# A change to a kernel

A Trainium2 kernel in raw Bass. Each change is traced through the code before it is run; then its result is given, and at the end why.

## The inputs

From the reference program:

~~~python
kernel_name = 'mk_lm_tower_d1_tok_ids256_r4_f20e33'
~~~

The reference program's inputs, by name, type and shape:

~~~text
x: int32 [4, 512]
L0_tok_emb: float32 [50257, 64]
L0_tok_W: float32 [64, 64, 9]
L0_tok_b: float32 [64]
L0_attn_W: float32 [64, 64]
L0_attn_a: float32 [128, 1]
L0_ffn_gate_w: float32 [64, 16]
L0_ffn_gate_b: float32 [16]
L0_ffn_w1: float32 [16, 64, 128]
L0_ffn_b1: float32 [16, 128]
L0_ffn_w2: float32 [16, 128, 64]
L0_ffn_b2: float32 [16, 64]
L0_ffn_gamma: float32 [64]
L0_ffn_beta: float32 [64]
~~~

## The kernel

This version passes the check below. Parts that the changes do not touch are left out, as marked.

~~~python
import concourse.bass as bass
# ... lines 2 to 17 stand in the diff
    FULL = WIN // PARTS
    REST = WIN - FULL * PARTS
    EDGE = 4 * HALF
    BIAS_ROW = REST + EDGE
    LAST = BIAS_ROW + 1
    NH = H + 2
    GROW = 32
    ALPHA, EPS = 0.01, 1e-5
    UP_SLOTS = 2
    HIDDEN_PAIRS = 2
# ... lines 28 to 30 left out
    with ctx:
        def sb(name, shape, dt=f32):
            return ctx.enter_context(nc.sbuf_tensor(name, shape, dt))
        def sem(name):
            return ctx.enter_context(nc.semaphore(name))
        ident = sb("ident", [PARTS, PARTS])
# ... lines 37 to 39 left out
        spread_no = sb("spread_no", [2 * GROW, PAIRS, PARTS])
        spread = sb("spread", [2 * GROW, PAIRS, PARTS], f32r)
        id_cols = sb("id_cols", [PARTS, BATCHES * TILES], i32)
        window_at = sb("window_at", [PARTS, BATCHES * TILES], i32)
        window_now = sb("window_now", [PARTS, TILES], i32)
        id_bc = sb("id_bc", [REST + EDGE, BATCHES * SEQ], i32)
        edge_no = sb("edge_no", [REST + EDGE, 1])
# ... lines 47 to 78 stand in the diff
        conv_out = sb("conv_out", [PARTS, SEQ // 2])
        h0 = sb("h0", [PARTS, TILES, H])
# ... lines 81 to 115 left out
        hidden = sb("hidden", [F, 2 * HIDDEN_PAIRS, SEQ])
# ... lines 117 to 125 left out
        bank = [ctx.enter_context(nc.psum_tensor(f"bank{n}", [PARTS, 512], f32)) for n in range(8)]
        ps_a, ps_b, ps_small, ps_wide = bank[0], bank[1], bank[2], bank[7]
        ps_up = bank[3:5]
        ps_down, ps_bc = bank[5], bank[6]
        turn_bank = (ps_b, ps_a)
        turned_h = ps_small[:, 256:512].rearrange("p (t a h) -> p a t h", t=2, a=2)
# ... lines 132 to 140 stand in the diff
        setup_chain = sem("setup_chain")
        edge_rows_ps, edge_rows_sb, edge_diff_sb, edge_ps, conv_w_made = [
            sem(n) for n in ("edge_rows_ps", "edge_rows_sb", "edge_diff_sb", "edge_ps", "conv_w_made")]
# ... lines 144 to 149 stand in the diff
        h0_saved, z1_made, z1_t_ps, z1_hi_made, z1_t_made, f2_ps, f1_ps, h_ps = [
            sem(n) for n in ("h0_saved", "z1_made", "z1_t_ps", "z1_hi_made", "z1_t_made", "f2_ps", "f1_ps",
                             "h_ps")]
        s_min_made, s_max_made, f2_diff_made, exp_a_made, exp_b_made, exp_r_made, exp_v_made = [
            sem(n) for n in ("s_min_made", "s_max_made", "f2_diff_made", "exp_a_made", "exp_b_made",
                             "exp_r_made", "exp_v_made")]
        probs_made, hv_made, att_done, att_made, att_neg_made, att_exp_made, h1_made, h1_beta_made = [
            sem(n) for n in ("probs_made", "hv_made", "att_done", "att_made", "att_neg_made", "att_exp_made", "h1_made",
# ... lines 158 to 163 left out
        rstd_made = [sem(f"rstd_made{n}") for n in range(3)]
        gates_t_ps, gates_hi_made, gates_t_made, z2_kept_made, conv_out_made, turned_ps = [
# ... lines 166 to 169 left out
        logits_made, spread_made = sem("logits_made"), sem("spread_made")
        front_chain, norm_chain, ffn_chain = sem("front_chain"), sem("norm_chain"), sem("ffn_chain")
# ... lines 172 to 174 left out
        def over_h(t, n=H):
            return t.unsqueeze(2).to_broadcast([PARTS, TILES, n])
        @block.sync
# ... lines 178 to 194 stand in the diff
                sp.dma_start(out[bass.ds(b, 1), :, :].rearrange("a (p q) h -> p (a q h)", q=TILES),
                             y_out[:, :, :].rearrange("p q h -> p (q h)")).then_inc(out_stored, 16)
            sp.wait_ge(out_stored, 16 * BATCHES + 1)
        @block.gpsimd
        def _(pool):
            pool.memset(ident[:, :], 0.0).then_inc(ident_made, 1)
            pool.memset(minus_half[:, :], -0.5).then_inc(const_made, 1)
# ... lines 202 to 225 stand in the diff
            def inverse_deviation(n, b):
                pool.wait_ge(var_made[n], b + 1)
                pool.tensor_tensor(ln[n]["rstd"][:, :], ln[n]["var"][:, :], minus_half[:, :], ALU.pow).then_inc(rstd_made[n], 1)
            def add_pair(b, pair):
                pool.wait_ge(scaled_made, b * PAIRS + pair + 1 + BC_SLOTS)
                now = scaled[:, pair % SUM_SLOTS, :]
                if pair == 1:
                    pool.wait_ge(fold_ps, b + 1)
                    pool.tensor_tensor(moe[:, :], scaled[:, 0, :], now, ALU.add).then_inc(moe_added, 1)
                else:
                    pool.wait_ge(moe_added, b * ADDS + pair)
                    pool.tensor_tensor(moe[:, :], moe[:, :], now, ALU.add).then_inc(moe_added, 1)
            def add_beta(b):
                pool.wait_ge(h1_made, b + 1)
                pool.tensor_tensor(tiles(h1_beta, b), h1[:, :, :],
                                   beta_bc[:, :].unsqueeze(1).to_broadcast([PARTS, TILES, H]), ALU.add).then_inc(h1_beta_made, 1)
            def iteration(front, ffn, ahead, gather_more):
                if ffn is not None:
                    for pair in range(1, 4):
                        add_pair(ffn, pair)
                if front is not None:
                    inverse_deviation(1, front)
                    add_beta(front)
                if gather_more:
                    gather_next(ahead, range(0, TILES // 2))
                if ffn is not None:
                    add_pair(ffn, 4)
                if gather_more:
                    gather_next(ahead, range(TILES // 2, TILES))
                if ffn is not None:
                    add_pair(ffn, 5)
                if ahead is not None:
                    inverse_deviation(0, ahead)
                if ffn is not None:
                    add_pair(ffn, 6)
# ... lines 261 to 274 stand in the diff
            iteration(BATCHES - 1, BATCHES - 2, None, False)
# ... lines 276 to 303 stand in the diff
            def copy_last_rows(b):
                act.wait_ge(win_t_ps, b * TILES + TILES)
                act.activation(win_t_last[0:REST, :], ps_wide[0:REST, :], ACT.Copy).then_inc(win_t_rest, 1)
# ... lines 307 to 314 stand in the diff
                act.activation(z1_t[0:H, :], ps_a[0:H, :], ACT.Copy).then_inc(z1_hi_made, 1)
            def exps(b):
# ... lines 317 to 320 left out
                act.activation(hv[:, :, H:H + 1], f2_diff[:, :].unsqueeze(2), ACT.Exp, scale=ALPHA).then_inc(exp_v_made, 1)
# ... lines 322 to 342 left out
            def copy_gates(b, pair):
                act.wait_ge(bc_ps, b * PAIRS + pair + 1)
                act.wait_ge(scaled_made, b * PAIRS + pair + 1)
                act.activation(gate_bc[:, pair % BC_SLOTS, :], ps_bc[:, :], ACT.Copy).then_inc(bc_made, 1)
# ... lines 347 to 351 left out
                copy_gates(b, pair)
            def turn_windows(b):
# ... lines 354 to 360 stand in the diff
                step(ffn, 0)
                if front is not None:
                    round_z1(front)
# ... lines 364 to 377 stand in the diff
                    save_h0(ahead)
                step(ffn, 6)
                if front is not None:
                    round_z2(front)
                step(ffn, 7)
                if front is not None:
# ... lines 384 to 396 stand in the diff
            iteration(None, BATCHES - 1, None)
        @block.tensor
        def _(pe):
            def split_matmul(dst, lhs, lhs_lo, rhs, rhs_lo):
                nc.tensor.matmul(dst, lhs, rhs, start=True, stop=False)
                return nc.tensor.matmul(dst, lhs_lo, rhs_lo, start=False, stop=True)
# ... lines 403 to 440 stand in the diff
                            windows = win_t[:, 2 * a:2 * a + 2, c, :]
                        else:
                            windows = win_t_last[0:LAST, a * SEQ // 2:(a + 1) * SEQ // 2]
                        last = nc.tensor.matmul(ps_small[a * H:(a + 1) * H, 0:SEQ // 2], w, windows,
                                                start=(c == 0), stop=(c == FULL))
                last.then_inc(conv_ps, 1)
            def turn_convolution(b):
                pe.wait_ge(conv_out_made, b + 1)
                for t in range(2):
                    last = nc.tensor.transpose(ps_small[:, SEQ // 2 + t * PARTS:SEQ // 2 + (t + 1) * PARTS],
                                               conv_out[:, t * PARTS:(t + 1) * PARTS], ident[:, :])
                last.then_inc(turned_ps, 1)
            def turn_z1(b):
                pe.wait_ge(ident_made, 2)
                pe.wait_ge(z1_made, b + 1)
                for q in range(TILES):
                    last = nc.tensor.transpose(ps_a[0:H, q * PARTS:(q + 1) * PARTS], z1[:, q, :], ident[:, :])
                last.then_inc(z1_t_ps, 1)
            def project(b):
# ... lines 460 to 463 left out
                for q in range(TILES):
                    cols = slice(q * PARTS, (q + 1) * PARTS)
                    last = split_matmul(small_nh[:, q, :], z1_t[:, cols], z1_t[0:H, cols], wh_hi[:, :], wh_lo[:, :])
# ... lines 467 to 503 left out
            def down(b, pair):
# ... lines 505 to 509 left out
                for a in range(2):
                    e = 2 * pair + a
                    last = nc.tensor.matmul(ps_down[a * H:(a + 1) * H, :], w2_sb[:, e, :], hidden[:, e % (2 * HIDDEN_PAIRS), :],
# ... lines 513 to 521 left out
            def fold_experts(b):
                pe.wait_ge(moe_added, b * ADDS + ADDS + 1)
# ... lines 524 to 530 stand in the diff
                step(ffn, 0)
                if front is not None:
                    turn_z1(front)
                step(ffn, 1)
                if front is not None:
                    project(front)
                step(ffn, 2)
# ... lines 538 to 547 stand in the diff
                    turn_convolution(ahead)
                step(ffn, 6)
                if front is not None:
                    turn_z2(front)
                step(ffn, 7)
                if front is not None:
# ... lines 554 to 572 stand in the diff
            iteration(BATCHES - 1, BATCHES - 2, None)
            iteration(None, BATCHES - 1, None)
        @block.vector
        def _(dve):
            done = [0]
            def linked(ins):
                done[0] += 1
                ins.then_inc(setup_chain, 1)
                dve.wait_ge(setup_chain, done[0])
            dve.wait_ge(ids_in, 16)
            linked(nc.vector.tensor_scalar(window_at[:, :], id_cols[:, :], float(HALF), 0.0, ALU.subtract, ALU.max))
# ... lines 584 to 622 stand in the diff
                count[chain] = count.get(chain, 0) + 1
# ... lines 624 to 631 left out
            def normalise(n, b, src, linker):
                t = ln[n]
                for q in range(TILES):
                    last = nc.vector.bn_stats(t["stats"][:, q, :], src[:, q, :])
# ... lines 636 to 638 left out
                for q in range(TILES):
                    last = nc.vector.bn_aggr(t["moments"][:, q, :], t["stats"][:, q, :])
                linker(last, b)
                nc.vector.tensor_scalar(t["var"][:, :].unsqueeze(2), t["moments"][:, :, 1:2], EPS, None, ALU.add).then_inc(var_made[n], 1)
            def scale(n, b, dst, src):
                dve.wait_ge(rstd_made[n], b + 1)
                for q in range(TILES):
                    last = nc.vector.tensor_scalar(dst[:, q, :], src[:, q, :], ln[n]["moments"][:, q, 0:1],
                                                   ln[n]["rstd"][:, q:q + 1], ALU.subtract, ALU.mult)
                return last
# ... lines 649 to 656 stand in the diff
                dve.wait_ge(h0_saved, b + 1)
# ... lines 658 to 660 left out
            def split_z1(b):
                dve.wait_ge(z1_hi_made, b + 1)
                nc.vector.tensor_tensor(z1_t[H:2 * H, :], ps_a[0:H, :], z1_t[0:H, :].bitcast(f32), ALU.subtract).then_inc(z1_t_made, 1)
# ... lines 664 to 681 left out
            def finish_attention(b):
# ... lines 683 to 691 left out
                nc.vector.scalar_tensor_tensor(h1[:, :, :], att_exp[:, :, :], -1.0, att_res[:, :, :], ALU.add, ALU.add).then_inc(h1_made, 1)
                dve.wait_ge(h1_made, b + 1)
# ... lines 694 to 696 left out
            def split_z2(b):
                dve.wait_ge(z2_hi_made, b + 1)
                nc.vector.tensor_tensor(z2_t[H:2 * H, :], ps_b[0:H, :], z2_t[0:H, :].bitcast(f32), ALU.subtract).then_inc(z2_t_made, 1)
            def choose_experts(b):
                dve.wait_ge(logits_ps, b + 1)
                nc.vector.tensor_tensor(logits[:, :, :], ps_wide[:, 0:TILES * E].rearrange("p (q e) -> p q e", q=TILES),
                                        gate_bias[:, :].unsqueeze(1).to_broadcast([PARTS, TILES, E]), ALU.add).then_inc(logits_made, 1)
                dve.wait_ge(windows_known, 2)
                dve.wait_ge(logits_made, b + 1)
                for q in range(TILES):
                    last = nc.vector.max(top[:, q, :], logits[:, q, :])
                f_link(last, b)
                nc.vector.tensor_tensor(gap[:, :].unsqueeze(2), top[:, :, 1:2], top[:, :, 0:1], ALU.subtract).then_inc(gap_made, 1)
                for q in range(TILES):
                    last = nc.vector.max_index(top_at[:, q, :], top[:, q, :], logits[:, q, :])
# ... lines 712 to 733 left out
            def finish_ffn(b):
                dve.wait_ge(fold_ps, b + 2)
                dve.wait_ge(z2_kept_made, b + 1)
                nc.vector.tensor_tensor(y[:, :, :], folded, tiles(z2_kept, b), ALU.add).then_inc(y_made, 1)
                dve.wait_ge(y_made, b + 2)
                normalise(2, b, y, e_link)
            def write_y(b):
                dve.wait_ge(out_stored, 16 * b + 1)
                e_link(scale(2, b, y_norm, y), b)
                e_link(nc.vector.tensor_tensor(y_gam[:, :, :], y_norm[:, :, :],
# ... lines 744 to 754 stand in the diff
                if front is not None:
                    split_z1(front)
                scale_pair(ffn, 1)
                if front is not None:
                    scores(front)
# ... lines 760 to 769 stand in the diff
                scale_pair(ffn, 4)
                scale_pair(ffn, 5)
                if ahead is not None:
                    norm_h0(ahead)
                scale_pair(ffn, 6)
                if front is not None:
                    split_z2(front)
                scale_pair(ffn, 7)
                if front is not None:
                    choose_experts(front)
                if ffn is not None:
                    finish_ffn(ffn)
                if ahead is not None:
                    make_z1(ahead)
                if ffn is not None:
                    write_y(ffn)
                for chain, links, here in ((front_chain, FRONT_LINKS, front), (norm_chain, NORM_LINKS, ahead),
# ... lines 787 to 802 stand in the diff
            iteration(None, BATCHES - 1, None)
def kernel(x, L0_tok_emb, L0_tok_W, L0_tok_b, L0_attn_W, L0_attn_a, L0_ffn_gate_w, L0_ffn_gate_b, L0_ffn_w1,
           L0_ffn_b1, L0_ffn_w2, L0_ffn_b2, L0_ffn_gamma, L0_ffn_beta):
# ... lines 806 to 809 left out
    batches, seq = x.shape
    tiles = seq // PARTS
# ... lines 812 to 841 stand in the diff
~~~

## The check

Each version is built for the chip and then run in the instruction-level simulator with its race detector on. The run must end, and the outputs must be finite and agree with the reference within bounds. A version can fail by a data race, a semaphore race, a deadlock, NaN or inf, wrong values, a read of memory that it has not written, or a refusal by the build. The simulator fills memory that was never written with NaN and refuses most reads of bytes that still belong to an earlier tile.

## Change 1, to the kernel above

~~~diff
--- before.py
+++ after.py
@@ -2,16 +2,15 @@
 from concourse import mybir
 from contextlib import ExitStack
 PARTS = 128
-def tower(nc, ids, id_row, emb, conv_rows, conv_taps, conv_b, att_w, att_wt, att_a,
-          gate_w, gate_b, w1, b1, w2, b2, gamma, beta, out):
+def tower(nc, ids, id_row, emb, conv_chunks, turned_small, dup_small, rows_bc, w1_dup, ffn_cols, experts, out):
     f32, f32r, i32, u32 = mybir.dt.float32, mybir.dt.float32r, mybir.dt.int32, mybir.dt.uint32
     ALU, ACT, AX = mybir.AluOpType, mybir.ActivationFunctionType, mybir.AxisListType.X
     VOCAB, H = emb.shape
-    TAPS = conv_taps.shape[1]
+    TAPS = turned_small.shape[1] // H - 2
     HALF = TAPS // 2
     BATCHES, SEQ, _ = out.shape
     TILES = SEQ // PARTS
-    E, F = b1.shape[1], b1.shape[0]
+    E, F = experts, ffn_cols.shape[0]
     PAIRS = E // 2
     ADDS = PAIRS - 1
     WIN = TAPS * H
@@ -47,32 +46,33 @@
         edge_high = sb("edge_high", [REST + EDGE, 1])
         edge_id = sb("edge_id", [REST + EDGE, 1])
         NV = TAPS + 2 * HALF
-        edge_rows = sb("edge_rows", [2 * NV, H])
+        edge_rows = sb("edge_rows", [2 * TAPS, H])
         edge_rows_t = sb("edge_rows_t", [H, 2 * NV])
         edge_diff = sb("edge_diff", [H, TAPS, EDGE])
-        taps = sb("taps", [H, TAPS, H])
-        conv_w = sb("conv_w", [PARTS, FULL, H])
-        conv_w_last = sb("conv_w_last", [LAST, H])
-        att_wt_dup = sb("att_wt_dup", [H, 2, H])
-        a_cols = sb("a_cols", [H, 2])
+        conv_w = sb("conv_w", [PARTS, FULL + 1, H])
+        conv_w_last = conv_w[:, FULL, :]
+        turned_raw = sb("turned_raw", [H, 2 + (2 + TAPS) * H])
+        a_cols = turned_raw[:, 0:2]
+        att_wt_dup = turned_raw[:, 2:2 + 2 * H]
+        taps = turned_raw[:, 2 + 2 * H:].rearrange("h (k o) -> h k o", k=TAPS)
         a_rep = sb("a_rep", [H, 2 + 2 * PARTS])
-        wh_raw = sb("wh_raw", [PARTS, NH])
+        dup_raw = sb("dup_raw", [PARTS, E + NH])
+        gate_raw, wh_raw = dup_raw[:, 0:E], dup_raw[:, E:E + NH]
         wh_hi = sb("wh_hi", [PARTS, NH], f32r)
         wh_lo = sb("wh_lo", [H, NH], f32r)
         wf_hi = sb("wf_hi", [PARTS, 2, PARTS], f32r)
         wf_lo = sb("wf_lo", [H, 2, PARTS], f32r)
-        gate_raw = sb("gate_raw", [PARTS, E])
         gate_hi = sb("gate_hi", [PARTS, E], f32r)
         gate_lo = sb("gate_lo", [H, E], f32r)
-        gate_bias = sb("gate_bias", [PARTS, E])
+        rows_raw = sb("rows_raw", [PARTS, E + 2 * H])
+        gate_bias, gamma_bc, beta_bc = rows_raw[:, 0:E], rows_raw[:, E:E + H], rows_raw[:, E + H:]
         w1_raw = sb("w1_raw", [PARTS, E * F])
         w1_hi = sb("w1_hi", [PARTS, E * F], f32r)
         w1_lo = sb("w1_lo", [H, E * F], f32r)
-        b1_cols = sb("b1_cols", [F, E])
-        w2_sb = sb("w2_sb", [F, E, H])
-        b2_cols = sb("b2_cols", [PARTS, PAIRS])
-        gamma_bc = sb("gamma_bc", [PARTS, H])
-        beta_bc = sb("beta_bc", [PARTS, H])
+        ffn_raw = sb("ffn_raw", [PARTS, E + PAIRS + E * H])
+        b1_cols, b2_cols = ffn_raw[:, 0:E], ffn_raw[:, E:E + PAIRS]
+        w2_sb = ffn_raw[:, E + PAIRS:].rearrange("f (e h) -> f e h", e=E)
+        win_first = sb("win_first", [PARTS, TILES, WIN])
         win = sb("win", [PARTS, TILES, WIN])
         win_t = sb("win_t", [PARTS, TILES, FULL, PARTS])
         win_t_last = sb("win_t_last", [96, SEQ])
@@ -132,9 +132,8 @@
         small_nh = ps_small[:, 0:TILES * NH].rearrange("p (q h) -> p q h", q=TILES)
         att_ps = ps_a[:, 0:TILES * (H + 1)].rearrange("p (q h) -> p q h", q=TILES)
         folded = ps_down[:, 0:TILES * H].rearrange("p (q h) -> p q h", q=TILES)
-        ids_in, rows_in, edge_in, conv_in, att_in, gate_in, w1_in, ffn_in, norm_in = [
-            sem(n) for n in ("ids_in", "rows_in", "edge_in", "conv_in", "att_in", "gate_in", "w1_in",
-                             "ffn_in", "norm_in")]
+        ids_in, rows_in, edge_in, conv_in, turned_in, dup_in, bc_in, w1_in, ffn_in = [
+            sem(n) for n in ("ids_in", "rows_in", "edge_in", "conv_in", "turned_in", "dup_in", "bc_in", "w1_in", "ffn_in")]
         const_made, ident_made, windows_known, edge_known = [
             sem(n) for n in ("const_made", "ident_made", "windows_known", "edge_known")]
         window_copied = sem("window_copied")
@@ -144,6 +143,7 @@
         a_rep_made, wa_ps, wa_hi_made, wa_made, gate_hi_made, gate_made, w1_hi_made, w1_made = [
             sem(n) for n in ("a_rep_made", "wa_ps", "wa_hi_made", "wa_made", "gate_hi_made", "gate_made",
                              "w1_hi_made", "w1_made")]
+        gathered_first = [sem(f"gathered_first{q}") for q in range(TILES)]
         gathered = [sem(f"gathered{q}") for q in range(TILES)]
         win_t_ps, win_t_act, win_t_dve, win_t_rest, edge_hot, conv_ps = [
             sem(n) for n in ("win_t_ps", "win_t_act", "win_t_dve", "win_t_rest", "edge_hot", "conv_ps")]
@@ -178,17 +178,9 @@
         def _(sp):
             sp.dma_start(id_cols[:, :], ids).then_inc(ids_in, 16)
             sp.dma_start(id_bc[REST:REST + EDGE, :], id_row.to_broadcast([EDGE, BATCHES * SEQ])).then_inc(rows_in, 16)
-            sp.dma_start(taps[:, :, :], conv_taps).then_inc(edge_in, 16)
-            sp.dma_start(conv_w[:, :, :], conv_rows[0:FULL * PARTS, :].rearrange("(c p) o -> p c o", p=PARTS)).then_inc(conv_in, 16)
-            sp.dma_start(conv_w_last[0:REST, :], conv_rows[FULL * PARTS:WIN, :]).then_inc(conv_in, 16)
-            sp.dma_start(conv_w_last[BIAS_ROW:LAST, :], conv_b).then_inc(conv_in, 16)
-            sp.dma_start(w1_raw[0:H, :], w1).then_inc(w1_in, 16)
-            sp.dma_start(w1_raw[H:2 * H, :], w1).then_inc(w1_in, 16)
-            sp.dma_start(w2_sb[:, :, :], w2).then_inc(ffn_in, 16)
-            sp.dma_start(b1_cols[:, :], b1).then_inc(ffn_in, 16)
-            sp.dma_start(b2_cols[:, :], b2).then_inc(ffn_in, 16)
-            sp.dma_start(beta_bc[:, :], beta.to_broadcast([PARTS, H])).then_inc(norm_in, 16)
-            sp.dma_start(gamma_bc[:, :], gamma.to_broadcast([PARTS, H])).then_inc(norm_in, 16)
+            sp.dma_start(conv_w[:, :, :].rearrange("p c o -> p (c o)"), conv_chunks).then_inc(conv_in, 16)
+            sp.dma_start(rows_raw[:, :], rows_bc.to_broadcast([PARTS, E + 2 * H])).then_inc(bc_in, 16)
+            sp.dma_start(w1_raw[:, :], w1_dup).then_inc(w1_in, 16)
             sp.sem_inc(out_stored, 1)
             with sp.Fori(0, BATCHES) as b:
                 sp.wait_ge(out_made, b + 1)
@@ -202,24 +194,20 @@
             pool.wait_ge(ident_made, 1)
             pool.affine_select(out=ident[:, :], in_=ident[:, :], compare_op=ALU.not_equal, fill=1.0, base=0,
                                pattern=[[-1, PARTS]], channel_multiplier=1).then_inc(ident_made, 1)
-            pool.wait_ge(ident_made, 2)
-            pool.iota(spread_no[0:GROW, :, :], pattern=[[2, PAIRS], [1, 2], [0, H]], base=0, channel_multiplier=-1,
-                      allow_small_or_imprecise_dtypes=True).then_inc(const_made, 1)
-            pool.iota(spread_no[GROW:2 * GROW, :, :], pattern=[[2, PAIRS], [1, 2], [0, H]], base=0, channel_multiplier=-1,
-                      allow_small_or_imprecise_dtypes=True).then_inc(const_made, 1)
             pool.iota(edge_no[REST:REST + EDGE, :], pattern=[[0, 1]], base=0, channel_multiplier=1,
                       allow_small_or_imprecise_dtypes=True).then_inc(const_made, 1)
-            def gather(b, q):
-                pool.indirect_dma_start(win[:, q, :], None, emb,
-                                        bass.IndirectOffsetOnAxis(ap=window_at[:, b * TILES + q:b * TILES + q + 1], axis=0)
-                                        ).then_inc(gathered[q], 16)
+            def gather(b, dst, arrived):
+                for q in range(TILES):
+                    pool.indirect_dma_start(dst[:, q, :], None, emb,
+                                            bass.IndirectOffsetOnAxis(ap=window_at[:, b * TILES + q:b * TILES + q + 1], axis=0)
+                                            ).then_inc(arrived[q], 16)
             def gather_next(b, tiles_now):
                 for q in tiles_now:
                     pool.wait_ge(windows_known, 2)
                     pool.wait_ge(win_t_ps, b * TILES + q + 1)
                     pool.tensor_copy(window_now[:, q:q + 1], window_at[:, bass.ds((b + 1) * TILES + q, 1)]).then_inc(window_copied, 1)
                     pool.wait_ge(windows_known, 2)
-                    pool.wait_ge(window_copied, b * TILES + q + 1)
+                    pool.wait_ge(window_copied, (b - 1) * TILES + q + 1)
                     pool.indirect_dma_start(win[:, q, :], None, emb,
                                             bass.IndirectOffsetOnAxis(ap=window_now[:, q:q + 1], axis=0)
                                             ).then_inc(gathered[q], 16)
@@ -261,14 +249,18 @@
                     add_pair(ffn, 7)
                     inverse_deviation(2, ffn)
             pool.wait_ge(windows_known, 2)
-            for q in range(TILES):
-                gather(0, q)
-            gather_next(0, range(TILES))
-            pool.wait_ge(const_made, 4)
+            gather(0, win_first, gathered_first)
+            gather(1, win, gathered)
+            pool.wait_ge(const_made, 2)
             inverse_deviation(0, 0)
-            pool.wait_ge(norm_in, 32)
+            pool.iota(spread_no[0:GROW, :, :], pattern=[[2, PAIRS], [1, 2], [0, H]], base=0, channel_multiplier=-1,
+                      allow_small_or_imprecise_dtypes=True).then_inc(const_made, 1)
+            pool.iota(spread_no[GROW:2 * GROW, :, :], pattern=[[2, PAIRS], [1, 2], [0, H]], base=0, channel_multiplier=-1,
+                      allow_small_or_imprecise_dtypes=True).then_inc(const_made, 1)
+            gather_next(1, range(TILES))
+            pool.wait_ge(bc_in, 16)
             pool.sem_inc(moe_added, 1)
-            iteration(0, None, 1, True)
+            iteration(0, None, 1, False)
             with pool.Fori(1, BATCHES - 2) as b:
                 iteration(b, b - 1, b + 1, True)
             iteration(BATCHES - 2, BATCHES - 3, BATCHES - 1, False)
@@ -276,28 +268,24 @@
             iteration(None, BATCHES - 1, None, False)
         @block.scalar
         def _(act):
-            act.dma_start(edge_rows[0:2 * HALF, :], emb[0:1, :].to_broadcast([2 * HALF, H])).then_inc(edge_in, 16)
-            act.dma_start(edge_rows[2 * HALF:NV, :], emb[0:TAPS, :]).then_inc(edge_in, 16)
-            act.dma_start(edge_rows[NV:NV + TAPS, :], emb[VOCAB - TAPS:VOCAB, :]).then_inc(edge_in, 16)
-            act.dma_start(edge_rows[NV + TAPS:2 * NV, :], emb[VOCAB - 1:VOCAB, :].to_broadcast([2 * HALF, H])).then_inc(edge_in, 16)
-            act.dma_start(a_cols[:, :], att_a).then_inc(att_in, 16)
-            act.dma_start(att_wt_dup[:, 0, :], att_wt).then_inc(att_in, 16)
-            act.dma_start(att_wt_dup[:, 1, :], att_wt).then_inc(att_in, 16)
-            act.dma_start(wh_raw[0:H, 0:H], att_w).then_inc(att_in, 16)
-            act.dma_start(wh_raw[H:2 * H, 0:H], att_w).then_inc(att_in, 16)
-            act.dma_start(gate_raw[0:H, :], gate_w).then_inc(gate_in, 16)
-            act.dma_start(gate_raw[H:2 * H, :], gate_w).then_inc(gate_in, 16)
-            act.dma_start(gate_bias[:, :], gate_b.to_broadcast([PARTS, E])).then_inc(gate_in, 16)
+            act.dma_start(edge_rows[0:TAPS, :], emb[0:TAPS, :]).then_inc(edge_in, 16)
+            act.dma_start(edge_rows[TAPS:2 * TAPS, :], emb[VOCAB - TAPS:VOCAB, :]).then_inc(edge_in, 16)
+            act.dma_start(turned_raw[:, :], turned_small).then_inc(turned_in, 16)
+            act.dma_start(dup_raw[:, 0:E + H], dup_small).then_inc(dup_in, 16)
+            act.dma_start(ffn_raw[:, :], ffn_cols).then_inc(ffn_in, 16)
             act.wait_ge(edge_rows_ps, 1)
-            act.activation(edge_rows_t[:, :], ps_up[0][0:H, 0:2 * NV], ACT.Copy).then_inc(edge_rows_sb, 1)
-            act.wait_ge(wa_ps, 1)
-            act.activation(wh_raw[:, H:NH], ps_down[:, 0:2], ACT.Copy).then_inc(wa_hi_made, 1)
-            act.activation(wf_hi[:, :, :].rearrange("p a b -> p (a b)"), ps_down[:, 2:2 + 2 * PARTS], ACT.Copy).then_inc(wa_hi_made, 1)
-            act.wait_ge(att_in, 16 * 5)
-            act.wait_ge(wa_hi_made, 2)
-            act.activation(wh_hi[:, :], wh_raw[:, :], ACT.Copy).then_inc(wa_hi_made, 1)
-            act.wait_ge(gate_in, 16 * 3)
-            act.activation(gate_hi[:, :], gate_raw[:, :], ACT.Copy).then_inc(gate_hi_made, 1)
+            act.activation(edge_rows_t[:, 0:2 * HALF], ps_up[0][0:H, 0:1].to_broadcast([H, 2 * HALF]), ACT.Copy).then_inc(edge_rows_sb, 1)
+            act.activation(edge_rows_t[:, 2 * HALF:NV + TAPS], ps_up[0][0:H, 0:2 * TAPS], ACT.Copy).then_inc(edge_rows_sb, 1)
+            act.activation(edge_rows_t[:, NV + TAPS:2 * NV], ps_up[0][0:H, 2 * TAPS - 1:2 * TAPS].to_broadcast([H, 2 * HALF]),
+                           ACT.Copy).then_inc(edge_rows_sb, 1)
+            def round_small_weights():
+                act.wait_ge(wa_ps, 1)
+                act.activation(wh_raw[:, H:NH], ps_down[:, 0:2], ACT.Copy).then_inc(wa_hi_made, 1)
+                act.activation(wf_hi[:, :, :].rearrange("p a b -> p (a b)"), ps_down[:, 2:2 + 2 * PARTS], ACT.Copy).then_inc(wa_hi_made, 1)
+                act.wait_ge(dup_in, 16)
+                act.wait_ge(wa_hi_made, 2)
+                act.activation(wh_hi[:, :], wh_raw, ACT.Copy).then_inc(wa_hi_made, 1)
+                act.activation(gate_hi[:, :], gate_raw, ACT.Copy).then_inc(gate_hi_made, 1)
             def copy_windows(b, q):
                 act.wait_ge(win_t_ps, b * TILES + q + 1)
                 act.activation(win_t[:, q, :, :].rearrange("p c t -> p (c t)"), turn_bank[q % 2][:, :], ACT.Copy).then_inc(win_t_act, 1)
@@ -307,8 +295,10 @@
             def copy_convolution(b):
                 act.wait_ge(conv_ps, b + 1)
                 act.activation(conv_out[:, :], ps_small[:, 0:SEQ // 2], ACT.Copy).then_inc(conv_out_made, 1)
-            def save_h0(b):
+            def save_h0(b, first=False):
                 act.wait_ge(turned_ps, b + 1)
+                if not first:
+                    act.wait_ge(h1_made, b)
                 act.activation(h0[:, :, :].rearrange("p (a t) h -> p a t h", a=2), turned_h, ACT.Copy).then_inc(h0_saved, 1)
             def round_z1(b):
                 act.wait_ge(z1_t_ps, b + 1)
@@ -354,7 +344,7 @@
                 copy_windows(b, 0)
                 copy_windows(b, 2)
                 copy_last_rows(b)
-            def iteration(front, ffn, ahead):
+            def iteration(front, ffn, ahead, first=False):
                 if ffn is not None:
                     hide(ffn, 0)
                     round_gates(ffn)
@@ -364,14 +354,17 @@
                 step(ffn, 1)
                 if front is not None:
                     exps(front)
+                if first:
+                    act.wait_ge(w1_in, 16)
+                    act.activation(w1_hi[:, :], w1_raw[:, :], ACT.Copy).then_inc(w1_hi_made, 1)
                 step(ffn, 2)
                 step(ffn, 3)
                 if front is not None:
                     exp_negative_part(front)
-                if ahead is not None:
+                if ahead is not None and not first:
                     turn_windows(ahead)
                 step(ffn, 4)
-                if ahead is not None:
+                if ahead is not None and not first:
                     copy_convolution(ahead)
                 step(ffn, 5)
                 if ahead is not None:
@@ -384,13 +377,14 @@
                     exp_gap(front)
             turn_windows(0)
             copy_convolution(0)
-            save_h0(0)
-            act.wait_ge(w1_in, 32)
-            act.activation(w1_hi[:, :], w1_raw[:, :], ACT.Copy).then_inc(w1_hi_made, 1)
+            save_h0(0, first=True)
+            round_small_weights()
+            turn_windows(1)
+            copy_convolution(1)
             act.sem_inc(hidden_made, UP_SLOTS)
             act.sem_inc(bc_made, 1)
-            iteration(0, None, 1)
-            act.wait_ge(ffn_in, 48)
+            iteration(0, None, 1, first=True)
+            act.wait_ge(ffn_in, 16)
             with act.Fori(1, BATCHES - 1) as b:
                 iteration(b, b - 1, b + 1)
             iteration(BATCHES - 1, BATCHES - 2, None)
@@ -403,38 +397,42 @@
             pe.sem_inc(down_ps, HIDDEN_PAIRS)
             pe.sem_inc(fold_ps, 1)
             pe.wait_ge(ident_made, 2)
-            pe.wait_ge(edge_in, 16 * 5)
-            nc.tensor.transpose(ps_up[0][0:H, 0:2 * NV], edge_rows[:, :], ident[0:2 * NV, 0:2 * NV]).then_inc(edge_rows_ps, 1)
-            pe.wait_ge(a_rep_made, 3)
-            nc.tensor.matmul(ps_down[:, 0:2 + 2 * PARTS], att_wt_dup[:, :, :].rearrange("f a h -> f (a h)"), a_rep[:, :],
-                             start=True, stop=True).then_inc(wa_ps, 1)
-            pe.wait_ge(edge_diff_sb, 1)
-            for k in range(TAPS):
-                last = nc.tensor.matmul(ps_up[1][REST:REST + EDGE, 0:H], edge_diff[:, k, :], taps[:, k, :],
-                                        start=(k == 0), stop=(k == TAPS - 1))
-            last.then_inc(edge_ps, 1)
-            def turn_windows(b):
-                for q in range(TILES):
-                    pe.wait_ge(gathered[q], 16 * (b + 1))
-                    if q == 0:
+            pe.wait_ge(edge_in, 16 * 2)
+            nc.tensor.transpose(ps_up[0][0:H, 0:2 * TAPS], edge_rows[:, :], ident[0:2 * TAPS, 0:2 * TAPS]).then_inc(edge_rows_ps, 1)
+            def weigh_edges():
+                pe.wait_ge(turned_in, 16)
+                pe.wait_ge(edge_diff_sb, 1)
+                for k in range(TAPS):
+                    last = nc.tensor.matmul(ps_up[1][REST:REST + EDGE, 0:H], edge_diff[:, k, :], taps[:, k, :],
+                                            start=(k == 0), stop=(k == TAPS - 1))
+                last.then_inc(edge_ps, 1)
+            def weigh_scores():
+                pe.wait_ge(a_rep_made, 3)
+                nc.tensor.matmul(ps_down[:, 0:2 + 2 * PARTS], att_wt_dup, a_rep[:, :], start=True, stop=True).then_inc(wa_ps, 1)
+            def turn_tile(q, source):
+                for c in range(FULL):
+                    nc.tensor.transpose(turn_bank[q % 2][:, c * PARTS:(c + 1) * PARTS],
+                                        source[:, q, c * PARTS:(c + 1) * PARTS], ident[:, :])
+                nc.tensor.transpose(ps_wide[0:REST, q * PARTS:(q + 1) * PARTS],
+                                    source[:, q, FULL * PARTS:WIN], ident[:, :]).then_inc(win_t_ps, 1)
+            def turn_windows(b, free_banks=False):
+                for q in range(TILES):
+                    pe.wait_ge(gathered[q], 16 * b)
+                    if q == 0 and not free_banks:
                         pe.wait_ge(s_max_made, b)
-                    elif q == 1:
+                    elif q == 1 and not free_banks:
                         pe.wait_ge(att_made, b)
                     elif q == 2:
                         pe.wait_ge(win_t_act, 2 * b + 1)
-                    else:
+                    elif q == 3:
                         pe.wait_ge(win_t_dve, 2 * b + 1)
-                    for c in range(FULL):
-                        nc.tensor.transpose(turn_bank[q % 2][:, c * PARTS:(c + 1) * PARTS],
-                                            win[:, q, c * PARTS:(c + 1) * PARTS], ident[:, :])
-                    nc.tensor.transpose(ps_wide[0:REST, q * PARTS:(q + 1) * PARTS],
-                                        win[:, q, FULL * PARTS:WIN], ident[:, :]).then_inc(win_t_ps, 1)
+                    turn_tile(q, win)
             def convolve(b):
                 pe.wait_ge(win_t_act, 2 * b + 2)
                 pe.wait_ge(win_t_dve, 2 * b + 2)
                 pe.wait_ge(win_t_rest, b + 1)
                 pe.wait_ge(edge_hot, b + 1)
-                weights = [conv_w[:, c, :] for c in range(FULL)] + [conv_w_last[:, :]]
+                weights = [conv_w[:, c, :] for c in range(FULL)] + [conv_w_last[0:LAST, :]]
                 for c, w in enumerate(weights):
                     for a in range(2):
                         if c < FULL:
@@ -524,7 +522,7 @@
                 for q in range(TILES):
                     last = nc.tensor.matmul(folded[:, q, :], moe[:, q * PARTS:(q + 1) * PARTS], fold[:, :], start=True, stop=True)
                 last.then_inc(fold_ps, 1)
-            def iteration(front, ffn, ahead):
+            def iteration(front, ffn, ahead, first=False):
                 if ffn is not None:
                     up(ffn, 0)
                     turn_gates(ffn)
@@ -538,10 +536,10 @@
                 step(ffn, 3)
                 if front is not None:
                     attend(front)
-                if ahead is not None:
+                if ahead is not None and not first:
                     turn_windows(ahead)
                 step(ffn, 4)
-                if ahead is not None:
+                if ahead is not None and not first:
                     convolve(ahead)
                 step(ffn, 5)
                 if ahead is not None:
@@ -554,19 +552,31 @@
                     gate(front)
                 if ffn is not None:
                     fold_experts(ffn)
-            turn_windows(0)
-            pe.wait_ge(conv_in, 48)
+            for q in range(TILES):
+                pe.wait_ge(gathered_first[q], 16)
+                if q == 2:
+                    pe.wait_ge(win_t_act, 1)
+                elif q == 3:
+                    pe.wait_ge(win_t_dve, 1)
+                turn_tile(q, win_first)
+            weigh_edges()
+            pe.wait_ge(conv_in, 16)
             pe.wait_ge(conv_w_made, 1)
             convolve(0)
+            weigh_scores()
             turn_convolution(0)
+            turn_windows(1, free_banks=True)
+            pe.wait_ge(h0_saved, 1)
+            convolve(1)
+            pe.wait_ge(conv_out_made, 2)
             pe.wait_ge(wa_hi_made, 3)
             pe.wait_ge(wa_made, 2)
             pe.wait_ge(gate_hi_made, 1)
             pe.wait_ge(gate_made, 1)
-            iteration(0, None, 1)
+            iteration(0, None, 1, first=True)
             pe.wait_ge(w1_hi_made, 1)
             pe.wait_ge(w1_made, 1)
-            pe.wait_ge(ffn_in, 48)
+            pe.wait_ge(ffn_in, 16)
             pe.wait_ge(spread_made, 2)
             with pe.Fori(2, BATCHES) as b:
                 iteration(b - 1, b - 2, b)
@@ -584,39 +594,47 @@
             nc.vector.tensor_scalar(window_at[:, :], window_at[:, :], float(VOCAB - TAPS), None, ALU.min).then_inc(windows_known, 2)
             nc.vector.memset(win_t_last[REST:96, :], 1.0).then_inc(setup_chain, 1)
             done[0] += 1
-            dve.wait_ge(att_in, 16 * 5)
-            nc.vector.tensor_copy(a_rep[:, 0:2], a_cols[:, 1:2].to_broadcast([H, 2])).then_inc(a_rep_made, 1)
-            nc.vector.tensor_copy(a_rep[:, 2:2 + PARTS], a_cols[:, 0:1].to_broadcast([H, PARTS])).then_inc(a_rep_made, 1)
-            nc.vector.tensor_copy(a_rep[:, 2 + PARTS:], a_cols[:, 1:2].to_broadcast([H, PARTS])).then_inc(a_rep_made, 1)
-            dve.wait_ge(const_made, 4)
+            dve.wait_ge(const_made, 2)
             edge = slice(REST, REST + EDGE)
             linked(nc.vector.tensor_scalar(edge_high[edge, :], edge_no[edge, :], 2.0 * HALF - 0.5, float(VOCAB - 2 * HALF),
                                            ALU.is_gt, ALU.mult))
             linked(nc.vector.scalar_tensor_tensor(edge_id[edge, :], edge_no[edge, :], float(-HALF), edge_high[edge, :], ALU.add, ALU.add))
             dve.wait_ge(rows_in, 16)
             linked(nc.vector.tensor_scalar(id_bc[edge, :], id_bc[edge, :], float(-HALF), float(VOCAB + HALF - 1), ALU.max, ALU.min))
-            dve.wait_ge(edge_rows_sb, 1)
+            dve.wait_ge(edge_rows_sb, 3)
             for k in range(TAPS):
                 for end, first, base in ((0, k, 2 * HALF + k), (1, NV + 1 + k, NV + k)):
                     last = nc.vector.tensor_scalar(edge_diff[:, k, end * 2 * HALF:(end + 1) * 2 * HALF],
                                                    edge_rows_t[:, first:first + 2 * HALF], edge_rows_t[:, base:base + 1],
                                                    None, ALU.subtract)
             last.then_inc(edge_diff_sb, 1)
-            dve.wait_ge(edge_ps, 1)
-            nc.vector.tensor_copy(conv_w_last[edge, :], ps_up[1][edge, 0:H]).then_inc(conv_w_made, 1)
-            dve.wait_ge(wa_hi_made, 3)
-            nc.vector.tensor_tensor(wh_lo[:, :], wh_raw[0:H, :], wh_hi[0:H, :].bitcast(f32), ALU.subtract).then_inc(wa_made, 1)
-            nc.vector.tensor_tensor(wf_lo[:, :, :].rearrange("p a b -> p (a b)"), ps_down[0:H, 2:2 + 2 * PARTS],
-                                    wf_hi[0:H, :, :].rearrange("p a b -> p (a b)").bitcast(f32), ALU.subtract).then_inc(wa_made, 1)
-            dve.wait_ge(gate_hi_made, 1)
-            nc.vector.tensor_tensor(gate_lo[:, :], gate_raw[0:H, :], gate_hi[0:H, :].bitcast(f32), ALU.subtract).then_inc(gate_made, 1)
+            dve.wait_ge(turned_in, 16)
+            nc.vector.tensor_copy(a_rep[:, 0:2], a_cols[:, 1:2].to_broadcast([H, 2])).then_inc(a_rep_made, 1)
+            nc.vector.tensor_copy(a_rep[:, 2:2 + PARTS], a_cols[:, 0:1].to_broadcast([H, PARTS])).then_inc(a_rep_made, 1)
+            nc.vector.tensor_copy(a_rep[:, 2 + PARTS:], a_cols[:, 1:2].to_broadcast([H, PARTS])).then_inc(a_rep_made, 1)
             for e in range(E):
                 last = nc.vector.memset(expert_no[:, :, e:e + 1], float(e))
-            linked(last)
             nc.vector.memset(gates_t[:, :].bitcast(f32), 0.0)
-            nc.vector.tensor_scalar(spread[:, :, :], spread_no[:, :, :], 0.0, None, ALU.is_equal).then_inc(spread_made, 1)
+            dve.wait_ge(ident_made, 2)
             nc.vector.tensor_copy(fold[0:H, :], ident[0:H, 0:H])
             nc.vector.tensor_copy(fold[H:2 * H, :], ident[H:2 * H, H:2 * H]).then_inc(spread_made, 1)
+            def finish_edges():
+                dve.wait_ge(conv_in, 16)
+                dve.wait_ge(edge_ps, 1)
+                nc.vector.tensor_copy(conv_w_last[edge, :], ps_up[1][edge, 0:H]).then_inc(conv_w_made, 1)
+            def split_small_weights():
+                dve.wait_ge(wa_hi_made, 3)
+                nc.vector.tensor_tensor(wh_lo[:, :], wh_raw[0:H, :], wh_hi[0:H, :].bitcast(f32), ALU.subtract).then_inc(wa_made, 1)
+                nc.vector.tensor_tensor(wf_lo[:, :, :].rearrange("p a b -> p (a b)"), ps_down[0:H, 2:2 + 2 * PARTS],
+                                        wf_hi[0:H, :, :].rearrange("p a b -> p (a b)").bitcast(f32), ALU.subtract).then_inc(wa_made, 1)
+                dve.wait_ge(gate_hi_made, 1)
+                nc.vector.tensor_tensor(gate_lo[:, :], gate_raw[0:H, :], gate_hi[0:H, :].bitcast(f32), ALU.subtract).then_inc(gate_made, 1)
+            def split_w1():
+                dve.wait_ge(w1_hi_made, 1)
+                nc.vector.tensor_tensor(w1_lo[:, :], w1_raw[0:H, :], w1_hi[0:H, :].bitcast(f32), ALU.subtract).then_inc(w1_made, 1)
+            def make_spread():
+                dve.wait_ge(const_made, 4)
+                nc.vector.tensor_scalar(spread[:, :, :], spread_no[:, :, :], 0.0, None, ALU.is_equal).then_inc(spread_made, 1)
             FRONT_LINKS, NORM_LINKS, FFN_LINKS = 14, 1, 3
             count = {}
             def link(ins, b, chain, per):
@@ -649,8 +667,9 @@
             def copy_windows(b, q):
                 dve.wait_ge(win_t_ps, b * TILES + q + 1)
                 nc.vector.tensor_copy(win_t[:, q, :, :].rearrange("p c t -> p (c t)"), turn_bank[q % 2][:, :]).then_inc(win_t_dve, 1)
-            def mark_edges(b):
-                dve.wait_ge(conv_ps, b)
+            def mark_edges(b, first=False):
+                if not first:
+                    dve.wait_ge(conv_ps, b)
                 nc.vector.tensor_scalar(win_t_last[edge, :], id_bc[edge, bass.ds(b * SEQ, SEQ)], edge_id[edge, :], None,
                                         ALU.is_equal).then_inc(edge_hot, 1)
             def norm_h0(b):
@@ -744,11 +763,11 @@
                                                gamma_bc[:, :].unsqueeze(1).to_broadcast([PARTS, TILES, H]), ALU.mult), b)
                 dve.wait_ge(h1_beta_made, b + 1)
                 nc.vector.tensor_tensor(y_out[:, :, :], y_gam[:, :, :], tiles(h1_beta, b), ALU.add).then_inc(out_made, 1)
-            def turn_windows(b):
-                mark_edges(b)
+            def turn_windows(b, first=False):
+                mark_edges(b, first)
                 copy_windows(b, 1)
                 copy_windows(b, 3)
-            def iteration(front, ffn, ahead):
+            def iteration(front, ffn, ahead, first=False):
                 if ffn is not None:
                     split_gates(ffn)
                 scale_pair(ffn, 0)
@@ -760,10 +779,13 @@
                 scale_pair(ffn, 2)
                 if front is not None:
                     make_probs(front)
+                if first:
+                    split_w1()
+                    make_spread()
                 scale_pair(ffn, 3)
                 if front is not None:
                     finish_attention(front)
-                if ahead is not None:
+                if ahead is not None and not first:
                     turn_windows(ahead)
                 if front is not None:
                     make_z2(front)
@@ -787,16 +809,18 @@
                                            (ffn_chain, FFN_LINKS, ffn)):
                     assert here is None or count.pop(chain) == links, (links, chain)
                 count.clear()
-            turn_windows(0)
+            turn_windows(0, first=True)
+            finish_edges()
             norm_h0(0)
+            split_small_weights()
+            turn_windows(1)
             make_z1(0)
             count.clear()
             dve.sem_inc(scaled_made, BC_SLOTS)
             dve.sem_inc(y_made, 1)
-            dve.wait_ge(w1_hi_made, 1)
-            nc.vector.tensor_tensor(w1_lo[:, :], w1_raw[0:H, :], w1_hi[0:H, :].bitcast(f32), ALU.subtract).then_inc(w1_made, 1)
-            iteration(0, None, 1)
-            dve.wait_ge(norm_in, 32)
+            dve.wait_ge(bc_in, 16)
+            iteration(0, None, 1, first=True)
+            dve.wait_ge(ffn_in, 16)
             with dve.Fori(1, BATCHES - 1) as b:
                 iteration(b, b - 1, b + 1)
             iteration(BATCHES - 1, BATCHES - 2, None)
@@ -812,30 +836,33 @@
     taps_w = np.asarray(L0_tok_W)
     hidden = taps_w.shape[0]
     by_tile = np.asarray(x).reshape(batches, PARTS, tiles)
+    experts, _, inner = np.asarray(L0_ffn_w1).shape
+    taps = taps_w.shape[2]
+    rows = taps * hidden
+    chunks = np.zeros((-(-rows // PARTS) * PARTS, hidden), taps_w.dtype)
+    chunks[:rows] = taps_w.transpose(2, 1, 0).reshape(rows, hidden)
+    chunks[rows + 4 * (taps // 2)] = np.asarray(L0_tok_b)
+    att_w, att_wt = np.asarray(L0_attn_W), np.asarray(L0_attn_W).T
+    gate_att = np.concatenate([np.asarray(L0_ffn_gate_w), att_w], axis=1)
+    w1 = np.asarray(L0_ffn_w1).transpose(1, 0, 2).reshape(hidden, -1)
     arrays = {
         "ids": by_tile.transpose(1, 0, 2).reshape(PARTS, batches * tiles),
         "id_row": by_tile.transpose(0, 2, 1).reshape(1, batches * seq),
         "emb": np.asarray(L0_tok_emb),
-        "conv_rows": taps_w.transpose(2, 1, 0).reshape(-1, hidden),
-        "conv_taps": taps_w.transpose(1, 2, 0),
-        "conv_b": np.asarray(L0_tok_b).reshape(1, -1),
-        "att_w": np.asarray(L0_attn_W),
-        "att_wt": np.asarray(L0_attn_W).T,
-        "att_a": np.asarray(L0_attn_a).reshape(2, hidden).T,
-        "gate_w": np.asarray(L0_ffn_gate_w),
-        "gate_b": np.asarray(L0_ffn_gate_b).reshape(1, -1),
-        "w1": np.asarray(L0_ffn_w1).transpose(1, 0, 2).reshape(hidden, -1),
-        "b1": np.asarray(L0_ffn_b1).T,
-        "w2": np.asarray(L0_ffn_w2).transpose(1, 0, 2),
-        "b2": np.asarray(L0_ffn_b2).reshape(-1, 2 * hidden).T,
-        "gamma": np.asarray(L0_ffn_gamma).reshape(1, -1),
-        "beta": np.asarray(L0_ffn_beta).reshape(1, -1),
+        "conv_chunks": chunks.reshape(-1, PARTS, hidden).transpose(1, 0, 2).reshape(PARTS, -1),
+        "turned_small": np.concatenate([np.asarray(L0_attn_a).reshape(2, hidden).T, att_wt, att_wt,
+                                        taps_w.transpose(1, 2, 0).reshape(hidden, -1)], axis=1),
+        "dup_small": np.concatenate([gate_att, gate_att], axis=0),
+        "rows_bc": np.concatenate([np.asarray(v).reshape(1, -1) for v in (L0_ffn_gate_b, L0_ffn_gamma, L0_ffn_beta)], axis=1),
+        "w1_dup": np.concatenate([w1, w1], axis=0),
+        "ffn_cols": np.concatenate([np.asarray(L0_ffn_b1).T, np.asarray(L0_ffn_b2).reshape(-1, PARTS).T,
+                                    np.asarray(L0_ffn_w2).transpose(1, 0, 2).reshape(inner, -1)], axis=1),
     }
     arrays = {name: np.ascontiguousarray(a) for name, a in arrays.items()}
     nc = bacc.Bacc("TRN2", target_bir_lowering=False, num_devices=1)
     args = {name: nc.dram_tensor(f"in_{name}", a.shape, mybir.dt.from_np(a.dtype), kind="ExternalInput").ap()
             for name, a in arrays.items()}
     out = nc.dram_tensor("out", (batches, seq, hidden), mybir.dt.float32, kind="ExternalOutput").ap()
-    tower(nc, out=out, **args)
+    tower(nc, experts=experts, out=out, **args)
     r = run_bass_kernel_spmd(nc, [{f"in_{name}": a for name, a in arrays.items()}], core_ids=[0])
     return r.results[0]["out"]
~~~

### Trace

1. The diff, hunk by hunk.
- Signature: packed inputs; `TAPS`, `F` come from new shapes, `E` from the argument `experts`.
- Allocations: `edge_rows` shrinks to `2*TAPS` rows; `conv_w_last` is chunk `FULL` of `conv_w`; views of `turned_raw`, `dup_raw`, `rows_raw`, `ffn_raw`; new `win_first`.
- Semaphores: `turned_in`, `dup_in`, `bc_in`, `gathered_first[q]`.
- Sync: five loads.
- Pool: iotas of `spread_no` move later; the `ident_made >= 2` wait goes; two prologue gathers; `window_copied` target shifts; `gather_next(1)` enters the prologue.
- Scalar: three copies into `edge_rows_t`; `round_small_weights`; `save_h0` waits `h1_made`; windows and convolution of batch 1 move to the prologue.
- Tensor: `weigh_edges`, `weigh_scores`, `turn_tile`, `gathered` target `16*b`, `free_banks`; banks `ps_a`, `ps_b`, `ps_wide`, `ps_small`, `ps_up`, `ps_down`.
- Vector: set-up reordered; `linked(last)` after the `expert_no` memsets removed; `mark_edges(first)`.
- Host: packing.

2. Shapes. From `TILES*PARTS` columns in a 512-wide bank and `2*H` partitions: TILES=4, SEQ=512, H=64, FULL=4. REST=64 gives WIN=576, TAPS=9, HALF=4, EDGE=16, BIAS_ROW=80, LAST=81. Host `chunks` has 640 rows; the bias lands at row 576+16=592, which is row 80 of chunk 4, equal to BIAS_ROW. Rows 64..79 arrive as zeros and `finish_edges` overwrites them after `conv_in >= 16`. `edge_rows_t`: columns 0:8 take row 0, 8:26 take 18 columns (NV+TAPS=26), 26:34 take column 17. That reproduces the old layout. `dup_small` is gate then `att_w`, width E+H, matching `dup_raw[:, 0:E + H]`. `win_first` adds 9216 bytes per partition; the total cannot be formed from the printed lines.

3. `const_made`. Increments in Pool order: `minus_half` (1), `edge_no` iota (2), then two `spread_no` iotas (3, 4). Vector waits for 2. Can an iota of `spread_no` meet that wait? Both are issued after `pool.wait_ge(const_made, 2)`, so the value 2 is made only by the first two. `make_spread` waits for 4, the full count.

4. Gather counts. `gather(1, win, gathered)` makes `gathered[q]`=16, and PE `turn_windows(1)` waits 16. `gather_next(1)` loads batch 2 after `win_t_ps >= 5+q` (tile q of batch 1 turned), giving 32 = 16*2. `window_copied` target for b=1 is q+1; loop b=1 calls `gather_next(2)` with target 5+q, after four earlier increments. The last loop trip, b=BATCHES-3, gathers batch BATCHES-1. The counts agree.

5. Does `gather_next(1)` block a producer? It needs PE `turn_windows(1)`, which needs `turn_convolution(0)` before it, `gathered[q]` at 16 from `gather(1, win, gathered)`, and the copies from Scalar and Vector. Vector reaches `turn_windows(1)` after `split_small_weights`, which needs `wa_hi_made >= 3`. Scalar produces that after `save_h0(0)`, and `wa_ps` comes from `weigh_scores`, which precedes `turn_convolution(0)`. `inverse_deviation(0, 0)` precedes `gather_next(1)` on Pool and needs only `norm_h0(0)`. No cycle in the prologue.

6. `free_banks=True`. Tile 0 of batch 1 writes `ps_b` and `ps_wide`, tile 1 writes `ps_a`. Their last readers are the batch 0 copies, waited for in `convolve(0)`: `win_t_act >= 2`, `win_t_dve >= 2`, `win_t_rest >= 1`. Tiles 2 and 3 wait `win_t_act >= 3` and `win_t_dve >= 3`. Writes to `win_t` for batch 1 follow `win_t_ps >= 5`, an increment on a transpose issued after the matmuls of `convolve(0)`. The Trainium skill, page "PSUM — Partial Sum Buffer", states that matmuls start and complete in program order, so those reads are finished.

7. `ps_small`. `convolve(1)` writes columns 0:256 after `h0_saved >= 1`, so the Scalar read of `turned_h` is over; `conv_out_made >= 1` was waited in `turn_convolution(0)`. `pe.wait_ge(conv_out_made, 2)` keeps `project(0)` off the bank until `copy_convolution(1)` has read it. `conv_out` is overwritten by Scalar after `conv_ps >= 2`, later in PE order than the transposes that read it. `turn_convolution(1)` writes 256:512, overlapping `small_nh` (264 columns). It stands after `attend(0)`, whose waits are left out. Before the change `convolve(ahead)` wrote this bank right after `attend`, under waits `s_max_made`, `att_made` and the copy counts. With `first` these waits are gone for trip 0, so the order rests on `attend` waiting for the readers of `small_nh`; the deciding lines are left out.

8. `h0`. `save_h0(1)` now waits `h1_made >= 1`, which replaces the chain that the skipped `turn_windows` carried. `h1_made` comes from `finish_attention(0)`, reached by Vector before `norm_h0(1)`; it needs `exp_negative_part(0)`, earlier on Scalar. `make_z1(0)` comes earlier on Vector. The new line orders the overwrite and makes no cycle.

9. `ps_a` at `turn_z1(0)`: the last readers are Vector's `copy_windows(1, 1)` and `(1, 3)`, covered by `win_t_dve >= 4` in `convolve(1)`. `ps_b` likewise by `win_t_act >= 4`, and `ps_wide` by `win_t_rest >= 2`.

10. `ps_down` is read by Scalar (`wa_hi_made` 1, 2) and by Vector after `wa_hi_made >= 3`; the third increment is issued after the wait for 2. PE waits `wa_made >= 2` before reuse. `gate_hi` reads `gate_raw` after `dup_in >= 16`. `ps_up[0]` is read by three Scalar copies, then waited through `edge_diff_sb`. `ps_up[1]` is read after `edge_ps`, and PE waits `conv_w_made`.

11. Same-engine neighbours on Vector. `mark_edges(0, first=True)` reads `id_bc` and `edge_id`, both written under `linked`. The memset of `win_t_last[REST:96]` is counted in `setup_chain` before those waits, so the edge write follows it. `mark_edges(1)` waits `conv_ps >= 1`. The `expert_no` memsets have lost their own link, and `gates_t` had none. Later Vector instructions increment semaphores that Vector waits on itself (`h1_made`, the chains) before `choose_experts`. The Trainium skill, page "PSUM — Partial Sum Buffer", calls the Vector queue strict FIFO, which supports that order. `fold` reads `ident` after the new `ident_made >= 2`. `spread_made` reaches 2 from `fold` and `make_spread`, and PE waits the full 2.

12. Loads. `a_cols` is read after `turned_in`; `taps` and `att_wt_dup` after PE's `turned_in` wait in `weigh_edges`. `gate_bias` and `gamma_bc` follow Vector's `bc_in` wait, `beta_bc` follows Pool's. `b2_cols`, `b1_cols` and `w2_sb` follow `ffn_in >= 16` on three engines. `w1_hi` is made after `exps(0)`; `split_w1` follows `make_probs(0)`, and neither waits on the other in a loop. `edge_in` is waited at the full 32.

13. Operands. Two of the three Scalar copies into `edge_rows_t` read PSUM with a zero step in the free dimension; the partitions still come from dimension 0, and offsets are whole fp32 elements. `wh_raw` at offset E keeps element alignment. The stationary views are contiguous in their last dimension.

14. Weighing. No printed line shows a fault. The counts, layouts and prologue order close. The riskiest new accesses are `save_h0(1)` over `h0`, closed by `act.wait_ge(h1_made, b)`, and `project(0)` on `ps_small`, closed by `pe.wait_ge(conv_out_made, 2)`. What stays open is `turn_convolution(1)` against readers of `small_nh`, a possible race in omitted lines, and SBUF space. The forecast is a pass.

Verdict before the run: it passes the check (chance of passing: 66 in 100).

### Result

The version failed with a data race.

~~~text
RaceCondition: Serialization hazard (Pool instruction with Q7 core 4 writing SBUF partitions 64-79 then Pool instruction with Q7 core 0 writing SBUF partitions 64-79): the earlier instruction is Pool instruction #8 and engine Pool is only synchronized with Pool instructions through #5 when the current instruction issues; two Q7 cores both reading, or both writing, the same 16 SBUF partitions at the same time can corrupt data and hang the Pool engine (seen on trn2 hardware). Make the Pool engine wait for the earlier instruction's completion before it issues the current one.
Earlier instruction:
I-79 :  PL TensorScalarAffineSelect out=[dt.float32@ident_set:[[128, 128], [1, 128]]] in=[R[Pool_val_1065353216_80], dt.float32@ident_set:[[128, 128], [1, 128]]] base=0 pattern=[[-1, 128]] channel_multiplier=1 compare_op=AluOpType.not_equal fill_value=nan  update:S[ident_made]++1
Current instruction:
I-82 :  PL Iota out=[dt.float32@edge_no_set+64:[[1, 16], [1, 1]]] pattern=[[0, 1]] base=0 channel_multiplier=1  update:S[const_made]++1
~~~

## Trying a fix

The message pairs `affine_select` on `ident`, Pool instruction #8, where Q7 core 4 writes partitions 64-79, with the `edge_no` iota, where core 0 writes them because cores are counted from `REST` = 64. Pool is synchronized only through #5. The change deleted `pool.wait_ge(ident_made, 2)` between them; that wait must return. The moved iotas repeat the slip twice. In `inverse_deviation(0, 0)` core 2 writes partitions 32-47, and core 0 writes them in the iota of `spread_no[GROW:2 * GROW]`; nothing on Pool waits for `rstd_made[0]`. Then core 2 writes them again in the `window_now` copy of `gather_next(1, ...)`, with `const_made` awaited only at 2, since `make_spread` comes too late to order it. Waits for `rstd_made[0]` at 1 and `const_made` at 4 supply completion and leave the moved work in place.

~~~diff
--- before.py
+++ after.py
@@ -195,4 +195,5 @@
             pool.affine_select(out=ident[:, :], in_=ident[:, :], compare_op=ALU.not_equal, fill=1.0, base=0,
                                pattern=[[-1, PARTS]], channel_multiplier=1).then_inc(ident_made, 1)
+            pool.wait_ge(ident_made, 2)
             pool.iota(edge_no[REST:REST + EDGE, :], pattern=[[0, 1]], base=0, channel_multiplier=1,
                       allow_small_or_imprecise_dtypes=True).then_inc(const_made, 1)
@@ -254,8 +255,10 @@
             pool.wait_ge(const_made, 2)
             inverse_deviation(0, 0)
+            pool.wait_ge(rstd_made[0], 1)
             pool.iota(spread_no[0:GROW, :, :], pattern=[[2, PAIRS], [1, 2], [0, H]], base=0, channel_multiplier=-1,
                       allow_small_or_imprecise_dtypes=True).then_inc(const_made, 1)
             pool.iota(spread_no[GROW:2 * GROW, :, :], pattern=[[2, PAIRS], [1, 2], [0, H]], base=0, channel_multiplier=-1,
                       allow_small_or_imprecise_dtypes=True).then_inc(const_made, 1)
+            pool.wait_ge(const_made, 4)
             gather_next(1, range(TILES))
             pool.wait_ge(bc_in, 16)
~~~

Each new wait counts only increments from Pool instructions already issued, so none can close a cycle, and the later `rstd_made[0]` increments are ordered after their wait. All three changes of core-to-partition mapping are then separated by completion. No space or count target changes. The remaining risk is a second fault hidden behind the first, most likely around `ps_small` in left-out lines; a pass is still more likely. Chance of passing: 77 in 100.

The patched version passed the check.

The run confirms that the three waits together pass; the patched version was not run on a chip. It cures the fault, and the moved work stays in place. It gives up overlap between the Pool instructions each wait separates. No run tested the `rstd_made[0]` and `const_made` waits alone, and the core 2 claim about `inverse_deviation(0, 0)` infers the height of `rstd` from left-out lines; the height of `window_now` is printed. "All three changes" undercounts: from the `edge_no` iota to `inverse_deviation(0, 0)` is a fourth, already ordered by `pool.wait_ge(const_made, 2)`.

## Why change 1 failed

The deciding rule comes from the message: two Q7 cores must not both read, or both write, the same 16 partitions at once, and it holds although `ident` and `edge_no` are different tensors. Before the change, `pool.wait_ge(ident_made, 2)` held every later Pool instruction until `affine_select` had completed. The message reports corruption and hangs seen on trn2.

The trace in hindsight. Step 1 recorded "the `ident_made >= 2` wait goes", and no later step asked what it ordered on Pool. Step 3 took the Pool instructions only as increments of `const_made`; step 11 checked neighbours on Vector alone. No step compared which Q7 core of two Pool instructions writes which partitions. Step 14's "No printed line shows a fault" was therefore false, and so was its claim that the prologue order closes: the order on Pool did not.

Step 1's "five loads" on Sync holds, as do the counts in steps 2 to 4. On the open question of step 7, `turn_convolution(1)` against readers of `small_nh`, the run of the patched version raised no race, though the lines that would settle it by reading are left out.

To carry over. When a change removes or moves a wait on Pool, or moves a Pool compute instruction, list the Pool instructions that no completion wait separates any more. Count the Q7 cores from each operand's start partition, and check whether two different cores both read, or both write, the same 16 partitions, even in different tensors. An `iota` on a slice starting at partition 64, directly behind a full-height Pool write, needs a wait on that write's completion.
